# A change to a kernel

A Trainium2 kernel in raw Bass. Each change is traced through the code before it is run; then its result is given, and at the end why.

## The inputs

From the reference program:

~~~python
kernel_name = 'mk_prb_d4_jaxref_r8_1f27cb'
~~~

The reference program's inputs, by name, type and shape:

~~~text
L0_attn_hidden_states: float32 [8, 256, 128]
L0_attn_Wq: float32 [128, 128]
L0_attn_Wk: float32 [128, 128]
L0_attn_Wv: float32 [128, 128]
L0_attn_Wlr: float32 [32, 128]
L0_attn_Wg: float32 [128, 128]
L0_attn_Wo: float32 [128, 128]
L0_attn_cq: float32 [128, 4]
L0_attn_ck: float32 [128, 4]
L0_attn_cv: float32 [128, 4]
L0_attn_W_in_init: float32 [1, 4, 16, 8]
L0_attn_W_out_init: float32 [1, 4, 16, 8]
L0_attn_ln_g: float32 [8]
L0_attn_ln_b: float32 [8]
L0_ffn_ternary_weight: int32 [128, 128]
L0_ffn_bias: float32 [128]
L0_ffn_act_scale: float32 []
L1_attn_W_DQ: float32 [64, 8]
L1_attn_W_UQ: float32 [8, 64]
L1_attn_W_DKV: float32 [128, 8]
L1_attn_W_UKV: float32 [16, 128]
L1_attn_W_QR: float32 [64, 8]
L1_attn_W_KR: float32 [64, 8]
L1_attn_W_O: float32 [8, 8]
L1_attn_q_norm_w: float32 [8]
L1_attn_k_norm_w: float32 [8]
L1_ffn_gate_w: float32 [8, 128]
L1_ffn_expert_w1: float32 [8, 128, 256]
L1_ffn_expert_w2: float32 [8, 256, 128]
L1_ffn_ln_gamma: float32 [128]
L1_ffn_ln_beta: float32 [128]
L2_attn_wq: float32 [128, 128]
L2_attn_wk: float32 [128, 128]
L2_attn_wv: float32 [128, 128]
L2_attn_wo: float32 [128, 128]
L2_attn_bo: float32 [128]
L2_ffn_Wg: float32 [16, 128]
L2_ffn_bg: float32 [16]
L2_ffn_Wgu: float32 [16, 128, 256]
L2_ffn_bgu: float32 [16, 256]
L2_ffn_Wd: float32 [16, 128, 128]
L2_ffn_bd: float32 [16, 128]
L3_attn_g1: float32 [128]
L3_attn_b1: float32 [128]
L3_attn_Wa: float32 [128, 128]
L3_attn_ba: float32 [128]
L3_attn_Wb: float32 [128, 128]
L3_attn_bb: float32 [128]
L3_attn_Wc: float32 [128, 128]
L3_attn_bc: float32 [128]
L3_attn_g2: float32 [128]
L3_attn_b2: float32 [128]
L3_attn_W1: float32 [128, 512]
L3_attn_bm1: float32 [512]
L3_attn_W2: float32 [512, 128]
L3_attn_bm2: float32 [128]
L3_ffn_w_gate: float32 [352, 128]
L3_ffn_w_up: float32 [352, 128]
L3_ffn_w_down: float32 [128, 352]
~~~

## The kernel

This version passes the check below. Parts that the changes do not touch are left out, as marked.

~~~python
import math
from contextlib import ExitStack
import concourse.bass as bass
from concourse import mybir
ALU = mybir.AluOpType
ACT = mybir.ActivationFunctionType
AX = mybir.AxisListType
F32 = mybir.dt.float32
BF16 = mybir.dt.bfloat16
F32R = mybir.dt.float32r
I32 = mybir.dt.int32
B, L, D = 8, 256, 128
H = 16
HD = D // H
P = 128
NT = B * L // P
TPB = L // P
N = B * L
CH = 512
NC = N // CH
TPC = CH // P
LN_EPS = 1e-5
def rep(ap, axis, n):
    shape = list(ap.shape)
    return ap.unsqueeze(axis).to_broadcast(shape[:axis] + [n] + shape[axis:])
# ... lines 26 to 31 left out
class Order:
    def __init__(self, engine, semaphore):
        self.engine, self.semaphore, self.base, self.turn, self.count = engine, semaphore, 0, 0, 0
    def mark(self, instruction):
        self.count += 1
        return instruction.then_inc(self.semaphore, 1)
    def settle(self):
        self.engine.wait_ge(self.semaphore, self.turn + (self.base + self.count))
    def then(self, instruction):
        self.mark(instruction)
        self.settle()
    def enter(self, i, per_turn):
        self.base, self.count, self.turn, self.per_turn = self.base + self.count, 0, i * per_turn, per_turn
    def leave(self, turns):
        assert self.count == self.per_turn, (self.count, self.per_turn)
        self.base, self.count, self.turn = self.base + turns * self.per_turn, 0, 0
# ... lines 48 to 51 left out
        self.xn = self.keep("xn", [P, NT, D])
        self.xnT = self.keep("xnT", [D, N])
        self.eye = self.keep("eye", [P, P])
# ... lines 55 to 58 left out
    def sem(self, name):
        self.sems.append(self.nc.alloc_semaphore(name=name))
        return self.sems[-1]
# ... lines 62 to 65 left out
class Loads:
    def __init__(self, core, local, stage, items):
        self.tensors = {name: local.enter_context(core.nc.sbuf_tensor(f"{stage}_{name}", shape, F32)) for name, shape, _ in items}
        self.items, self.loaded = items, core.sem(f"{stage}_loads")
    def issue(self, sp):
        for name, shape, view in self.items:
            out = self.tensors[name]
            sp.dma_start(out[:, :, :] if len(shape) == 3 else out[:, :], view).then_inc(self.loaded, 16)
    def wait(self, engine):
        engine.wait_ge(self.loaded, 16 * len(self.items))
    def __getitem__(self, name):
        return self.tensors[name]
def load_x(core, x_dram, fast):
    nc, loaded = core.nc, core.sem("x_loaded")
    pool_done = core.sem("x_pool_done")
    with nc.Block() as block:
# ... lines 82 to 90 left out
        def _(pool):
# ... lines 92 to 95 left out
            for eye in (core.eye, core.eye16):
                order.mark(nc.gpsimd.affine_select(
                    out=eye[:, :], in_=eye[:, :], compare_op=ALU.not_equal, fill=1.0,
                    base=0, pattern=[[-1, P]], channel_multiplier=1))
            order.settle()
            order.then(nc.gpsimd.memset(core.head_of[:, :], 1.0))
            for sign, base in ((1, 0), (-1, HD - 1)):
# ... lines 103 to 114 stand in the diff
        eps_col = sb("eps_col", [P, 1])
        turned = [local.enter_context(nc.psum_tensor(f"{name}_turned{i}", [P, CH], F32)) for i in range(2)]
        dve_order = core.sem(f"{name}_dve_order")
# ... lines 118 to 121 left out
        turned_taken = core.sem(f"{name}_turned_taken")
        with nc.Block() as block:
# ... lines 124 to 128 left out
            def _(pool):
                for z in zero:
                    z.zero()
            @block.vector
# ... lines 133 to 141 stand in the diff
                dve.wait_ge(std_ready, 1)
                order.then(nc.vector.reciprocal(rstd[:, :], std[:, :]))
                for t in range(NT):
                    nc.vector.tensor_scalar(dst[:, t, :], src[:, t, :], mean_var[:, t, 0:1], rstd[:, t:t + 1],
                                            ALU.subtract, ALU.mult).then_inc(normed, 1)
# ... lines 147 to 180 left out
class Fast:
    def __init__(self, core, local, weights_dram, taps_dram, w_in_dram, w_out_dram, g_dram, b_dram):
        def sb(n, shape, dtype=F32):
            return local.enter_context(core.nc.sbuf_tensor(f"l0_{n}", shape, dtype))
        self.core, self.weights_dram = core, weights_dram
        self.taps_dram, self.first_drams, self.affine_drams = taps_dram, (w_in_dram, w_out_dram), (g_dram, b_dram)
        self.zeroed, self.weights_in, self.consts_in = core.sem("l0_zeroed"), core.sem("l0_weights_in"), core.sem("l0_consts_in")
        self.firsts_in, self.cleared = core.sem("l0_firsts_in"), core.sem("l0_cleared")
        self.weights = sb("weights", [D, SLOTS, 48])
# ... lines 190 to 192 left out
        self.rows = [sb(f"rows{j}", [P, NCK, B, 2, CK]) for j in range(3)]
# ... lines 194 to 208 left out
    def issue(self, sp):
        for h in range(H):
            own = slice(h * HD, (h + 1) * HD)
            sp.dma_start(self.taps[own, :, :], self.taps_dram[h].rearrange("(j d) t -> d j t", d=HD)).then_inc(self.consts_in, 16)
        for h in range(H):
            own = slice(h * HD, (h + 1) * HD)
            for j, dram in enumerate(self.first_drams):
                sp.dma_start(self.first[own, j, :], dram[h].rearrange("i d -> d i"), allow_slow_non_contiguous=True).then_inc(self.firsts_in, 16)
        for dst, src in zip((self.ln_g, self.ln_b), self.affine_drams):
            sp.dma_start(dst[:, :], src).then_inc(self.firsts_in, 16)
# ... lines 219 to 227 left out
        order.then(pool.affine_select(out=self.norm_back[:, :, :], in_=self.norm_back[:, :, :], compare_op=ALU.not_equal, fill=1.0,
                                      base=0, pattern=[[-H, B], [-1, H], [0, HD]], channel_multiplier=1))
# ... lines 230 to 238 left out
        order.then(pool.affine_select(out=self.token_sel[:, :, :, :], in_=self.token_sel[:, :, :, :], compare_op=ALU.not_equal,
                                      fill=1.0, base=0, pattern=[[-64, 2], [-1, HH], [-HH, 8]], channel_multiplier=1))
        for half in (4, 2, 1):
# ... lines 242 to 246 left out
        order.then(pool.affine_select(out=self.later[:, :], in_=self.later[:, :], compare_op=ALU.is_gt, fill=0.0,
                                      base=0, pattern=[[-1, P]], channel_multiplier=1))
# ... lines 249 to 252 left out
        for j, weights in enumerate((self.w_in, self.w_out)):
# ... lines 254 to 257 left out
        for half in range(2):
# ... lines 259 to 266 left out
def l0_project(core, fast):
# ... lines 268 to 270 left out
    with ExitStack() as local:
        def sb(n, shape):
            return local.enter_context(nc.sbuf_tensor(f"l0p_{n}", shape, F32))
# ... lines 274 to 293 left out
        with nc.Block() as block:
# ... lines 295 to 310 left out
            def _(pe):
                def project(j):
                    weights = fast.project[:, j, :, :].rearrange("p h d -> p (h d)")
# ... lines 314 to 486 left out
        def sb(n, shape):
            return local.enter_context(nc.sbuf_tensor(f"l0s_{n}", shape, F32))
        def ps(n, shape=(P, CH)):
            return local.enter_context(nc.psum_tensor(f"l0s_{n}_ps", list(shape), F32))
        def pair(n, shape):
            return [sb(f"{n}{i}", shape) for i in range(2)]
# ... lines 493 to 505 left out
        turned = pair("turned", [P, 2, P])
        scale, inv, bias = sb("scale", [P, 1]), sb("inv", [P, 1]), sb("bias", [P, D])
        level, spare, mean, square = sb("level", [P, P]), sb("spare", [P, P]), sb("mean", [P, H]), sb("square", [P, H, HD])
# ... lines 509 to 517 left out
        def sem(n):
            return core.sem(f"l0s_{n}")
        drawn = sem("drawn")
        scored, down, exped, ready = ({n: sem(f"{n}_{x}") for n in SETS} for x in ("scored", "down", "exped", "ready"))
# ... lines 522 to 791 left out
        def sb(n, shape, dtype=F32):
            return local.enter_context(nc.sbuf_tensor(f"l0f_{n}", shape, dtype))
        def ps(n, shape):
            return local.enter_context(nc.psum_tensor(f"l0f_{n}", shape, F32))
# ... lines 796 to 799 left out
        gated = sb("gated", [D, N])
        heads = ps("heads", [D, BANKS, PER_BANK, 2, 4, CK])
        gate_ps = [ps(f"gate{i}", [D, CH]) for i in range(2)]
        result = [ps(f"result{i}", [P, TPC, D]) for i in range(2)]
# ... lines 804 to 920 left out
        def sb(n, shape, dtype=F32):
            return local.enter_context(core.nc.sbuf_tensor(f"{stage}r_{n}", shape, dtype))
        self.core, self.experts, self.choices = core, experts, choices
# ... lines 924 to 926 left out
        self.xn = self.sent[0][:, :, 0:D]
        self.rows = sb("rows", [P, self.tiles, columns])
        self.ranks, self.carry = sb("ranks", [P, experts]), sb("carry", [P, experts, NT])
        self.before, self.all = sb("before", [P, P]), sb("all", [P, P])
# ... lines 931 to 933 left out
        self.best, self.spare = sb("best", [P, NT]), sb("spare", [P, NT, experts])
# ... lines 935 to 946 left out
        self.loaded = [core.sem(f"{stage}r_loaded{c}") for c in range(NC)]
    def zero(self):
        pool = self.core.nc.gpsimd
        pool.memset(self.rows[:, :, :], 0.0).then_inc(self.blank, 1)
        pool.wait_ge(self.blank, 1)
        pool.iota(self.rows[:, :, D:D + 1].bitcast(I32), [[P, self.tiles], [1, 1]], base=N * self.choices,
                  channel_multiplier=1).then_inc(self.blank, 1)
        for i in range(self.choices):
            pool.iota(self.sent[i][:, :, D:D + 1].bitcast(I32), [[P, NT], [1, 1]], base=i * N, channel_multiplier=1)
        for e in range(self.experts):
            pool.memset(self.ranks[:, e:e + 1], float(self.experts - e))
        for j in range(self.tiles):
            pool.memset(self.tile_at[:, j:j + 1], float(j * P))
        pool.memset(self.one[:, :], 1.0)
        pool.memset(self.all[:, :], 1.0)
        pool.memset(self.before[:, :], 1.0)
        pool.memset(self.carry[:, :, :], 1.0).then_inc(self.drawn, 1)
        pool.wait_ge(self.drawn, 1)
        pool.memset(self.carry[:, :, 0:1], 0.0)
        pool.affine_select(out=self.before[:, :], in_=self.before[:, :], compare_op=ALU.is_gt, fill=0.0, base=0,
                           pattern=[[1, P]], channel_multiplier=-1).then_inc(self.drawn, 1)
    def issue(self, sp):
        sp.wait_ge(self.blank, 2)
        sp.dma_start(self.rows_dram.rearrange("(t p) d -> p t d", p=P), self.rows[:, :, :]).then_inc(self.blanked, 16)
# ... lines 971 to 1034 left out
        rows = self.rows_dram.rearrange("(t p) d -> p t d", p=P)
# ... lines 1036 to 1053 left out
        def sb(n, shape, dtype=F32):
            return local.enter_context(core.nc.sbuf_tensor(f"l1_{n}", shape, dtype))
# ... lines 1056 to 1073 left out
        def sb(n, shape, dtype=F32):
            return local.enter_context(nc.sbuf_tensor(f"l1p_{n}", shape, dtype))
        def ps(n, shape):
            return local.enter_context(nc.psum_tensor(f"l1p_{n}", shape, F32))
        left, right = ([loads[n] for n in names] for names in (("dq", "dkv", "kr"), ("uq", "ukv", "qr")))
        maps = sb("maps", [D, 4, HD])
        wide = sb("wide", [D, 4 * D + E1])
        gain = loads["gain"]
# ... lines 1082 to 1090 left out
        turned = [ps(f"turned{i}", [P, CH]) for i in range(2)]
# ... lines 1092 to 1100 left out
        turned_made, turned_taken = core.sem("l1p_turned_made"), core.sem("l1p_turned_taken")
# ... lines 1102 to 1261 left out
        def sb(n, shape, dtype=F32):
            return local.enter_context(nc.sbuf_tensor(f"l1a_{n}", shape, dtype))
        def ps(n, shape):
            return local.enter_context(nc.psum_tensor(f"l1a_{n}", shape, F32))
# ... lines 1266 to 1269 left out
        weights = [sb(f"weights{i}", [P, CH]) for i in range(2)]
# ... lines 1271 to 1274 left out
        part = sb("part", [P, TPB, D])
# ... lines 1276 to 1292 left out
        earlier, totals = (out_ps[:, :, :].rearrange("p t d -> p (t d)")[:, i * NT * E1:(i + 1) * NT * E1] for i in range(2))
# ... lines 1294 to 1456 left out
                def finish(b):
                    dve.wait_ge(out_made, (b + 1) * 2)
                    order.then(nc.vector.reciprocal(rsum[:, :, :], out_ps[:, :, D:D + H]))
                    for tile in range(TPB):
                        order.mark(nc.vector.tensor_tensor(part[:, tile, :].rearrange("p (h o) -> p h o", o=HD),
                                                           out_ps[:, tile, 0:D].rearrange("p (h o) -> p h o", o=HD),
                                                           rep(rsum[:, tile, :], 2, HD), ALU.mult))
                    order.settle()
                    rows = core.x[:, bass.ds(b * TPB, TPB), :]
                    order.then(nc.vector.tensor_tensor(rows, rows, part[:, :, :], ALU.add))
# ... lines 1467 to 1497 left out
        def sb(n, shape):
            return local.enter_context(core.nc.sbuf_tensor(f"l1e_{n}", shape, F32))
# ... lines 1500 to 1514 left out
    def wait(self, pe, j):
        if j == 0:
            pe.wait_ge(self.w_in, 32 * self.HELD)
        elif j >= self.HELD:
            pe.wait_ge(self.later_in[j - self.HELD], 32)
def l1_experts(core, lat, route, experts):
# ... lines 1521 to 1523 left out
    with ExitStack() as local:
        def sb(n, shape, dtype=F32):
            return local.enter_context(nc.sbuf_tensor(f"l1e_{n}", shape, dtype))
        def ps(n, shape):
            return local.enter_context(nc.psum_tensor(f"l1e_{n}", shape, F32))
# ... lines 1529 to 1532 left out
        prob, share, scale = sb("prob", [P, NT]), sb("share", [P, NT]), sb("scale", [P, NT])
        done, mixed = sb("done", [P, T, D]), sb("mixed", [P, NT, D])
        stats, mean_var = sb("stats", [P, NT, 6]), sb("mean_var", [P, NT, 2])
        rstd, minus, eps_col = sb("rstd", [P, NT]), sb("minus", [P, NT]), sb("eps_col", [P, 1])
        turned, up, down = ([ps(f"{n}{i}", [P, CH]) for i in range(2)] for n in ("turned", "up", "down"))
# ... lines 1538 to 1540 left out
        turned_made, turned_taken = core.sem("l1e_turned_made"), core.sem("l1e_turned_taken")
        upped, bent = core.sem("l1e_upped"), core.sem("l1e_bent")
        downed, down_taken = core.sem("l1e_downed"), core.sem("l1e_down_taken")
# ... lines 1544 to 1548 left out
        with nc.Block() as block:
# ... lines 1550 to 1602 left out
            def _(act):
# ... lines 1604 to 1615 left out
                for t in range(BY_ACT):
                    nc.scalar.activation(mixed[:, t, :], mixed[:, t, :], ACT.Identity, bias=minus[:, t:t + 1],
                                         scale=rstd[:, t:t + 1]).then_inc(act_normed, 1)
# ... lines 1619 to 1672 left out
ALPHA, CLAMP = 1.702, 7.0
KV = D + H
class Linear:
    def __init__(self, core, local):
        def sb(n, shape, dtype=F32):
            return local.enter_context(core.nc.sbuf_tensor(f"l2_{n}", shape, dtype))
# ... lines 1679 to 1682 left out
class Gated:
    HELD = 20
    def __init__(self, core, local, tiles, wgu_dram, wd_dram):
        def sb(n, shape, dtype=F32):
            return local.enter_context(core.nc.sbuf_tensor(f"l2e_{n}", shape, dtype))
        self.drams = wgu_dram, wd_dram
        self.wgu, self.wd = sb("wgu", [D, self.HELD, 2 * F2]), sb("wd", [F2, self.HELD, D])
        self.index, self.half = sb("index", [P, 1], I32), sb("half", [P, 2])
# ... lines 1691 to 1700 left out
    def wait(self, pe, j):
        if j == 0:
            pe.wait_ge(self.w_in, 32 * self.HELD)
        elif j >= self.HELD:
            pe.wait_ge(self.later_in[j - self.HELD], 32)
def l2_loads(core, local, wq, wkvr, wo, bo, bg, bgu, bd):
    return Loads(core, local, "l2a", [
        ("wq", [D, D], wq), ("wkvr", [D, KVR], wkvr), ("wo", [D, D], wo), ("bo", [P, D], bo.partition_broadcast(P)),
        ("bg", [P, E2], bg.partition_broadcast(P)), ("bgu", [F2, E2, 2], bgu), ("bd", [E2, D], bd)])
def l2_attention(core, lin, loads, route, gated, four):
# ... lines 1711 to 1717 stand in the diff
        wq, wkvr, wo, bo, bg, bgu, bd = (loads[n] for n in ("wq", "wkvr", "wo", "bo", "bg", "bgu", "bd"))
        k = sb("k", [P, NT, D])
        v = sb("v", [P, NT, D + 1])
        low, low_k = ([sb(f"{n}{i}", [P, CH]) for i in range(2)] for n in ("low", "low_k"))
# ... lines 1722 to 1730 left out
        with ExitStack() as first_half, nc.Block() as block:
# ... lines 1732 to 1736 left out
            def _(sp):
                sp.wait_ge(route.tiled, 1)
                for j in range(Gated.HELD // 2):
                    gated.load(sp, route, j)
            @block.gpsimd
            def _(pool):
                nc.gpsimd.iota(gated.index[:, :], [[1, 1]], base=0, channel_multiplier=1).then_inc(indexed, 1)
# ... lines 1744 to 1749 stand in the diff
            @block.tensor
            def _(pe):
                loads.wait(pe)
# ... lines 1753 to 1763 left out
                def sums(b):
# ... lines 1765 to 1866 left out
        with ExitStack() as second_half, nc.Block() as block:
            def ps(n, shape):
                return second_half.enter_context(nc.psum_tensor(f"l2b_{n}", shape, F32))
            attended = [ps(f"attended{i}", [P, TPB, KV]) for i in range(2)]
            turned = [ps(f"turned{i}", [D, L]) for i in range(2)]
            result = [ps(f"result{i}", [P, TPB, D]) for i in range(2)]
# ... lines 1873 to 1878 left out
            order_sem = core.sem("l2b_dve_order")
            attended_made, mean_ready, turned_made, turned_taken, result_made, added = (
# ... lines 1881 to 1938 left out
            def _(act):
                def keep_shares(c):
                    act.wait_ge(share_turned, c + 1)
                    nc.scalar.copy(shareT[:, c * CH:(c + 1) * CH], side[c % 2][0:E2, :]).then_inc(share_kept, 1)
# ... lines 1943 to 1945 left out
                for b in range(B):
                    act.wait_ge(turned_made, b + 1)
                    nc.scalar.copy(meanT[b % 2][:, :], turned[b % 2][:, :]).then_inc(turned_taken, 1)
                    if 1 <= b < NC:
# ... lines 1950 to 1956 stand in the diff
                    nc.vector.tensor_tensor(rows, rows, result[b % 2][:, :, :], ALU.add).then_inc(added, 1)
                for b in range(B):
# ... lines 1959 to 1968 left out
                    if b == 0:
                        dve.wait_ge(bias_chosen, 1)
                        chosen = side[1][:, F2:F2 + 2 * T].rearrange("p (j t) -> p j t", j=2)
                        nc.vector.tensor_scalar_mul(gated.bias[:, 0, :], chosen[:, 0, :], ALPHA).then_inc(bias_ready, 1)
# ... lines 1973 to 1983 stand in the diff
    with ExitStack() as local:
        def sb(n, shape, dtype=F32):
            return local.enter_context(nc.sbuf_tensor(f"l2e_{n}", shape, dtype))
        def ps(n, shape):
            return local.enter_context(nc.psum_tensor(f"l2e_{n}", shape, F32))
        rowsT = [sb(f"rowsT{i}", [D, P]) for i in range(3)]
        bent, lift, hidden = ([sb(f"{n}{i}", [F2, P]) for i in range(2)] for n in ("bent", "lift", "hidden"))
        done = sb("done", [P, T, D])
        mixed = [sb(f"mixed{i}", [P, NT, D]) for i in range(2)]
        turned, gate_ps, up_ps, down = ([ps(f"{n}{i}", [P, CH]) for i in range(2)] for n in ("turned", "gate_ps", "up_ps", "down"))
        dve_order = core.sem("l2e_dve_order")
        turned_made, turned_taken = core.sem("l2e_turned_made"), core.sem("l2e_turned_taken")
        gate_made, up_made, bent_in, lifted, made_hidden = (core.sem(f"l2e_{n}") for n in ("gate_made", "up_made", "bent_in", "lifted", "made_hidden"))
        downed, down_taken = core.sem("l2e_downed"), core.sem("l2e_down_taken")
        with nc.Block() as block:
            @block.sync
            def _(sp):
# ... lines 2001 to 2006 stand in the diff
                for j in range(T):
                    pool.wait_ge(down_taken, j + 1)
                    route.return_rows(done, j)
# ... lines 2010 to 2043 left out
            def _(act):
                for j in range(T):
# ... lines 2046 to 2048 left out
                    nc.scalar.activation(bent[j % 2][:, :], gate_ps[j % 2][:, 0:P], ACT.Silu, bias=gated.bias[:, 0, j:j + 1],
                                         scale=ALPHA).then_inc(bent_in, 1)
# ... lines 2051 to 2054 left out
            def _(dve):
# ... lines 2056 to 2061 left out
                def take_down(j):
                    route.wait_rows(dve, j)
                    dve.wait_ge(downed, j + 1)
                    nc.vector.tensor_scalar(done[:, j, :], down[j % 2][:, 0:P], route.rows[:, j, D + 1:D + 2], None,
                                            ALU.mult).then_inc(down_taken, 1)
# ... lines 2067 to 2069 left out
                for j in range(T):
# ... lines 2071 to 2074 left out
                    if j >= 2:
                        dve.wait_ge(downed, j - 1)
                    nc.vector.scalar_tensor_tensor(hidden[j % 2][:, :], bent[j % 2][:, :], TOP, lift[j % 2][:, :],
                                                   ALU.min, ALU.mult).then_inc(made_hidden, 1)
# ... lines 2079 to 2089 stand in the diff
BLK = 16
KT3 = 3
WIDTHS = [P, P, W3 - 2 * P]
XB, HB = D // BLK, W3 // BLK
# ... lines 2094 to 2099 left out
EXPONENT = 0x7F800000
BELOW_ONE = 1.0 - 2.0 ** -24
GRAIN = 0.75 * 2.0 ** 23
def fp4_scales(nc, order, source, scale, inv):
    order.then(nc.vector.tensor_reduce(scale, source, AX.X, ALU.max, apply_absolute_value=True))
    order.then(nc.vector.tensor_scalar(scale, scale, 1.0 / 6.0, 1e-12, ALU.mult, ALU.max))
    order.then(nc.vector.reciprocal(inv, scale))
    order.then(nc.vector.tensor_scalar_mul(inv, inv, BELOW_ONE))
def fp4_levels(nc, order, source, inv, level, grain, last=True):
    order.then(nc.vector.tensor_tensor(level, source, inv, ALU.mult))
    order.then(nc.vector.tensor_scalar(grain.bitcast(I32), level.bitcast(I32), EXPONENT, None, ALU.bitwise_and))
    order.then(nc.vector.tensor_scalar(grain, grain, 1.0, GRAIN, ALU.max, ALU.mult))
    order.then(nc.vector.tensor_tensor(level, level, grain, ALU.add))
    if last:
        order.then(nc.vector.tensor_tensor(level, level, grain, ALU.subtract))
class Four:
    def __init__(self, core, local, w_gate_dram, w_up_dram, w_down_dram):
        def sb(n, shape, dtype=F32):
            return local.enter_context(core.nc.sbuf_tensor(f"l3q_{n}", shape, dtype))
        self.core, self.drams = core, (w_gate_dram, w_up_dram, w_down_dram)
        self.weights = sb("weights", [P, WB, BLK])
        self.wlevel, self.wgrain = sb("wlevel", [P, WB, BLK]), sb("wgrain", [P, WB, BLK])
# ... lines 2122 to 2128 stand in the diff
            return local.enter_context(core.nc.sbuf_tensor(f"l3q_{n}", shape, dtype))
        self.gate_upT, self.downT = sb("gate_upT", [D, 2 * W3]), sb("downT", [P, KT3, D])
        self.xlevel, self.xgrain = sb("xlevel", [P, NT * XB, BLK]), sb("xgrain", [P, NT * XB, BLK])
        self.xscale, self.xinv = sb("xscale", [P, NT * XB]), sb("xinv", [P, NT * XB])
        self.silu, self.up = ([sb(f"{n}{b}", [P, TPB, W3]) for b in range(B)] for n in ("silu", "up"))
        self.turned, self.taken = core.sem("l3q_turned"), core.sem("l3q_taken")
    def issue(self, sp):
        sp.wait_ge(self.zeroed, 1)
        for part, src in zip(self.rows, self.drams):
            for k, width in enumerate(WIDTHS):
                sp.dma_start(part[0:width, k * XB:(k + 1) * XB, :].rearrange("p b e -> p (b e)"),
                             src[k * P:k * P + width, :]).then_inc(self.loaded, 16)
# ... lines 2141 to 2163 stand in the diff
            for k, width in enumerate(WIDTHS):
                last = nc.tensor.transpose(bank[:, k * P:k * P + width], part[0:width, k * XB:(k + 1) * XB, :].rearrange("p b e -> p (b e)"),
                                           eye[0:width, 0:width])
            last.then_inc(self.turned, 1)
        flat = self.down_rows.rearrange("p b e -> p (b e)")
        for k, width in enumerate(WIDTHS):
            last = nc.tensor.transpose(banks[2][0:width, k * P:(k + 1) * P], flat[:, k * P:k * P + width], eye[:, :])
        last.then_inc(self.turned, 1)
    def take(self, act, banks):
        nc = self.core.nc
        for i in range(2):
            act.wait_ge(self.turned, i + 1)
            nc.scalar.copy(self.gate_upT[:, i * W3:(i + 1) * W3], banks[i][:, 0:W3]).then_inc(self.taken, 1)
        act.wait_ge(self.turned, 3)
        nc.scalar.copy(self.downT[:, 0:2, :].rearrange("p k d -> p (k d)"), banks[2][:, 0:2 * P]).then_inc(self.taken, 1)
        nc.scalar.copy(self.downT[0:WIDTHS[2], 2, :], banks[2][0:WIDTHS[2], 2 * P:3 * P]).then_inc(self.taken, 1)
def l3_norms(core, inner, hT, loads, norms, four):
    nc = core.nc
# ... lines 2182 to 2192 stand in the diff
        with nc.Block() as block:
            @block.sync
            def _(sp):
                for load in loads:
                    load.issue(sp)
            @block.vector
            def _(dve):
# ... lines 2200 to 2217 stand in the diff
                for t in range(NT):
                    nc.vector.tensor_scalar(inner[:, t, :], core.x[:, t, :], mean_var[:, t, 0:1], both[:, t:t + 1],
                                            ALU.subtract, ALU.mult).then_inc(normed, 1)
            @block.scalar
            def _(act):
                four.take(act, banks)
                act.wait_ge(var_ready, 1)
                nc.scalar.activation(std[:, :], mean_var[:, :, 1], ACT.Sqrt, bias=eps_col[:, :]).then_inc(std_ready, 1)
                act.wait_ge(left_ready, 1)
                nc.scalar.activation(left[:, :], left[:, :], ACT.Sqrt, bias=eps_col[:, :]).then_inc(left_rooted, 1)
                loads[0].wait(act)
                for c in range(NC):
                    act.wait_ge(turned_ready, c + 1)
                    nc.scalar.activation(hT[:, c * CH:(c + 1) * CH], turned[c % 2][:, :], ACT.Identity, bias=norms[:, 1:2],
                                         scale=norms[:, 0:1]).then_inc(turned_taken, 1)
# ... lines 2233 to 2238 stand in the diff
                    for j in range(TPC):
                        t = c * TPC + j
                        pe.wait_ge(normed, t + 1)
                        last = nc.tensor.transpose(turned[c % 2][:, j * P:(j + 1) * P], inner[:, t, :], core.eye[:, :])
                    last.then_inc(turned_ready, 1)
def l3_recurrence(core, hT, y, loads, four):
    nc = core.nc
    HALF = NT * XB // 2
    with ExitStack() as local:
        def sb(n, shape, dtype=F32):
            return local.enter_context(nc.sbuf_tensor(f"l3r_{n}", shape, dtype))
# ... lines 2250 to 2253 left out
        gate_ps, up_ps = (local.enter_context(nc.psum_tensor(f"l3r_{n}", [P, TPB, CH], F32)) for n in ("gate", "up"))
        pre = [bank[:, i, :] for bank in (gate_ps, up_ps) for i in range(2)]
        x_turn = local.enter_context(nc.psum_tensor("l3r_x_turn", [D, L], F32))
        turned = [local.enter_context(nc.psum_tensor(f"l3r_turned{i}", [P, TPC, D], F32)) for i in range(2)]
        made, bent = core.sem("l3r_made"), core.sem("l3r_bent")
        dve_order, scanned = core.sem("l3r_dve_order"), core.sem("l3r_scanned")
        turned_made, turned_taken = core.sem("l3r_turned_made"), core.sem("l3r_turned_taken")
        x_leveled, x_ready, x_turned, x_taken, gated, kept = (
            core.sem(f"l3r_{n}") for n in ("x_leveled", "x_ready", "x_turned", "x_taken", "gated", "kept"))
        STEPS = 3 * NC
        with nc.Block() as block:
# ... lines 2265 to 2316 left out
            def _(act):
# ... lines 2318 to 2326 left out
                for b in range(B):
                    if b + 1 < B:
                        if b >= 1:
                            act.wait_ge(gated, 2 * b)
                        take_input(b + 1)
                    for t in range(TPB):
                        act.wait_ge(gated, 2 * b + t + 1)
                        nc.scalar.activation(four.silu[b][:, t, :], gate_ps[:, t, 0:W3], ACT.Silu)
                        nc.scalar.copy(four.up[b][:, t, :], up_ps[:, t, 0:W3]).then_inc(kept, 1)
            @block.vector
            def _(dve):
# ... lines 2338 to 2343 stand in the diff
                    fp4_levels(nc, order, source, rep(four.xinv[:, part], 2, BLK), level, grain, last=False)
                    nc.vector.tensor_tensor(level, level, grain, ALU.subtract).then_inc(x_leveled, 1)
                for c in range(NC):
                    cols = slice(c * CH, (c + 1) * CH)
                    dve.wait_ge(bent, 3 * (c + 1))
                    a, b, gate = abc[:, 0, cols], abc[:, 1, cols], abc[:, 2, cols]
                    order.then(nc.vector.scalar_tensor_tensor(b, a, 1.0, b, ALU.subtract, ALU.mult))
                    for s in range(CH // L):
                        part = slice(c * CH + s * L, c * CH + (s + 1) * L)
                        order.mark(nc.vector.tensor_tensor_scan(state[:, part], abc[:, 0, part], abc[:, 1, part], 0.0,
                                                                ALU.mult, ALU.subtract))
# ... lines 2355 to 2363 stand in the diff
        def sb(n, shape, dtype=F32):
            return local.enter_context(nc.sbuf_tensor(f"l3t_{n}", shape, dtype))
        def pair(n, shape):
            return [sb(f"{n}{i}", shape) for i in range(2)]
        def ps(n, shape):
            return local.enter_context(nc.psum_tensor(f"l3t_{n}", shape, F32))
        w1, w2, bias1, bias2 = (loads[n] for n in ("w1", "w2", "bias1", "bias2"))
# ... lines 2371 to 2383 stand in the diff
            @block.sync
            def _(sp):
                view = out_dram.rearrange("b (s p) d -> p (b s) d", p=P)
                for b in range(B):
                    rows = slice(b * TPB, (b + 1) * TPB)
                    sp.wait_ge(whole, b + 1)
                    sp.dma_start(view[:, rows, :], core.x[:, rows, :]).then_inc(stored, 16)
# ... lines 2391 to 2400 stand in the diff
                        pool.wait_ge(h_turned, b - 1)
                    nc.gpsimd.tensor_tensor(h4[b % 2][:, :, :].rearrange("p t (k e) -> p (t k) e", e=BLK), level[b % 2][:, :, :],
                                            rep(scale[b % 2][:, :], 2, BLK), ALU.mult).then_inc(h_ready, 1)
            @block.tensor
            def _(pe):
                loads.wait(pe)
# ... lines 2407 to 2413 left out
                def descend(c):
# ... lines 2415 to 2421 left out
                    last.then_inc(downed, 1)
                def turn_hidden(b):
                    pe.wait_ge(h_ready, b + 1)
                    if b:
                        pe.wait_ge(h_taken, 2 * b)
                    for t in range(TPB):
                        for k, width in enumerate(WIDTHS):
# ... lines 2429 to 2441 stand in the diff
                    if c + 1 < NC:
                        climb(c + 1)
# ... lines 2444 to 2450 left out
            def _(act):
# ... lines 2452 to 2468 left out
                for b in range(NC, B):
                    take_hidden(b)
# ... lines 2471 to 2480 stand in the diff
                def finish(b):
# ... lines 2482 to 2499 stand in the diff
    return [nc.dram_tensor(f"{stage}_{n}", shape, F32, kind="Internal").ap()
            for n, shape in (("rows", (tiles * P, columns)), ("done", (choices * N + tiles * P, D)))]
def build(nc, io, out_dram):
    with ExitStack() as stack:
        core = Core(nc, stack)
# ... lines 2505 to 2512 left out
        with ExitStack() as local:
# ... lines 2514 to 2516 left out
            loads = l1_loads(core, local, io["l1_dq"], io["l1_uq"], io["l1_dkv"], io["l1_ukv"], io["l1_kr"], io["l1_qr"],
# ... lines 2518 to 2523 left out
        with ExitStack() as last:
            four = Four(core, last, io["l3_w_gate"], io["l3_w_up"], io["l3_w_down"])
            with ExitStack() as local:
                lin = Linear(core, local)
                tiles = 2 * NT + E2 - 1
# ... lines 2529 to 2537 stand in the diff
            four.enter(last)
            norms = loads[0]["norms"]
            inner, y = (last.enter_context(nc.sbuf_tensor(f"l3_{n}", [P, NT, D], F32)) for n in ("inner", "y"))
# ... lines 2541 to 2547 stand in the diff
    g = {k: np.asarray(v) for k, v in inputs.items()}
    out = {"x": g["L0_attn_hidden_states"]}
# ... lines 2550 to 2598 left out
~~~

## The check

Each version is built for the chip and then run in the instruction-level simulator with its race detector on. The run must end, and the outputs must be finite and agree with the reference within bounds. A version can fail by a data race, a semaphore race, a deadlock, NaN or inf, wrong values, a read of memory that it has not written, or a refusal by the build. The simulator fills memory that was never written with NaN and refuses most reads of bytes that still belong to an earlier tile.

## Change 1, to the kernel above

~~~diff
--- before.py
+++ after.py
@@ -103,12 +103,12 @@
                 order.then(nc.gpsimd.affine_select(
                     out=core.head_of[:, :], in_=core.head_of[:, :], compare_op=ALU.is_ge, fill=0.0,
                     base=base, pattern=[[-sign * HD, H]], channel_multiplier=sign))
-def layer_norm(core, name, src, dst, dstT, eps, gain=None, shift=None, ready=None, loads=(), zero=()):
+def layer_norm(core, name, src, dst, dstT, eps, gain=None, shift=None, ready=None, loads=(), zero=(), made_stats=None):
     nc = core.nc
     with ExitStack() as local:
         def sb(n, shape, dtype=F32):
             return local.enter_context(nc.sbuf_tensor(f"{name}_{n}", shape, dtype))
-        stats = sb("stats", [P, NT, 6])
+        stats = made_stats if made_stats is not None else sb("stats", [P, NT, 6])
         mean_var = sb("mean_var", [P, NT, 2])
         std = sb("std", [P, NT])
         rstd = sb("rstd", [P, NT])
@@ -133,9 +133,10 @@
             def _(dve):
                 order = Order(dve, dve_order)
                 order.mark(nc.vector.memset(eps_col[:, :], eps))
-                for t in range(NT):
-                    order.mark(nc.vector.bn_stats(stats[:, t, :], src[:, t, :]))
-                order.settle()
+                if made_stats is None:
+                    for t in range(NT):
+                        order.mark(nc.vector.bn_stats(stats[:, t, :], src[:, t, :]))
+                    order.settle()
                 for t in range(NT):
                     last = nc.vector.bn_aggr(mean_var[:, t, :], stats[:, t, :])
                     order.mark(last) if t < NT - 1 else last.then_inc(var_ready, 1)
@@ -1711,7 +1712,7 @@
     nc = core.nc
     EPS = 1e-6
     T = route.tiles
-    EARLY = 9
+    EARLY = 7
     with ExitStack() as local:
         def sb(n, shape, dtype=F32):
             return local.enter_context(nc.sbuf_tensor(f"l2a_{n}", shape, dtype))
@@ -1744,6 +1745,7 @@
                 nc.gpsimd.memset(v[:, :, D:D + 1], 1.0).then_inc(ones_in, 1)
                 loads.wait(pool)
                 nc.gpsimd.tensor_tensor(core.x[:, :, :], core.x[:, :, :], rep(bo[:, :], 1, NT), ALU.add).then_inc(biased, 1)
+                four.zero()
                 pool.wait_ge(shared, 2)
                 route.spread_rows(0, range(NT))
                 route.spread_rows(1, range(EARLY))
@@ -1950,7 +1952,7 @@
                         keep_shares(b)
             @block.vector
             def _(dve):
-                order, weights_order = Order(dve, order_sem), Order(dve, four.w_order)
+                order = Order(dve, order_sem)
                 def finish(b):
                     dve.wait_ge(result_made, b + 1)
                     rows = core.x[:, b * TPB:(b + 1) * TPB, :]
@@ -1973,11 +1975,9 @@
                         nc.vector.tensor_scalar_add(gated.bias[:, 1, :], chosen[:, 1, :], 1.0).then_inc(bias_ready, 1)
                     if b >= 2:
                         finish(b - 2)
-                    if b < 6:
-                        four.round_part(dve, weights_order, b)
                 finish(B - 2)
                 finish(B - 1)
-def l2_experts(core, route, gated):
+def l2_experts(core, route, gated, four):
     nc = core.nc
     TOP = ALPHA * CLAMP / (1.0 + math.exp(-ALPHA * CLAMP))
     T, HELD = route.tiles, Gated.HELD
@@ -2001,6 +2001,8 @@
                 for j in range(T - HELD):
                     sp.wait_ge(downed, j + 1)
                     gated.load(sp, route, j + HELD)
+                    if j == 4:
+                        four.issue(sp)
                 route.load_results(sp, mixed)
             @block.gpsimd
             def _(pool):
@@ -2079,11 +2081,14 @@
                     if j >= 1:
                         take_down(j - 1)
                 take_down(T - 1)
+                four.round_weights(dve, order)
                 for c in range(NC):
                     dve.wait_ge(route.loaded[c], 32)
                     rows = slice(c * TPC, (c + 1) * TPC)
                     for results in mixed:
                         order.then(nc.vector.tensor_tensor(core.x[:, rows, :], core.x[:, rows, :], results[:, rows, :], ALU.add))
+                    for t in range(c * TPC, (c + 1) * TPC):
+                        order.mark(nc.vector.bn_stats(four.x_stats[:, t, :], core.x[:, t, :]))
 F3 = 4 * D
 FK = F3 // P
 W3 = 352
@@ -2122,7 +2127,9 @@
         self.wscale, self.winv = sb("wscale", [P, WB]), sb("winv", [P, WB])
         self.rows = [self.weights[:, i * KT3 * XB:(i + 1) * KT3 * XB, :] for i in range(2)]
         self.down_rows = self.weights[:, 2 * KT3 * XB:, :]
-        self.loaded, self.zeroed, self.w_order = (core.sem(f"l3q_{n}") for n in ("loaded", "zeroed", "w_order"))
+        self.x_stats, self.y_stats = sb("x_stats", [P, NT, 6]), sb("y_stats", [P, NT, 6])
+        self.mean_var, self.rstd = sb("mean_var", [P, NT, 2]), sb("rstd", [P, NT])
+        self.loaded, self.zeroed = core.sem("l3q_loaded"), core.sem("l3q_zeroed")
     def enter(self, local):
         core = self.core
         def sb(n, shape, dtype=F32):
@@ -2141,23 +2148,15 @@
         sp.dma_start(self.down_rows.rearrange("p b e -> p (b e)"), self.drams[2]).then_inc(self.loaded, 16)
     def zero(self):
         self.core.nc.gpsimd.memset(self.weights[:, :, :], 0.0).then_inc(self.zeroed, 1)
-    def round_part(self, dve, order, part):
+    def round_weights(self, dve, order):
         nc, weights, level, grain = self.core.nc, self.weights[:, :, :], self.wlevel[:, :, :], self.wgrain[:, :, :]
         scale, inv = self.wscale[:, :], self.winv[:, :]
-        if part == 0:
-            dve.wait_ge(self.loaded, 16 * 7)
-            fp4_scales(nc, order, weights, scale, inv)
-        elif part == 1:
-            order.then(nc.vector.tensor_tensor(level, weights, rep(inv, 2, BLK), ALU.mult))
-        elif part == 2:
-            order.then(nc.vector.tensor_scalar(grain.bitcast(I32), level.bitcast(I32), EXPONENT, None, ALU.bitwise_and))
-            order.then(nc.vector.tensor_scalar(grain, grain, 1.0, GRAIN, ALU.max, ALU.mult))
-        elif part == 3:
-            order.then(nc.vector.tensor_tensor(level, level, grain, ALU.add))
-        elif part == 4:
-            order.then(nc.vector.tensor_tensor(level, level, grain, ALU.subtract))
-        else:
-            order.then(nc.vector.tensor_tensor(weights, level, rep(scale, 2, BLK), ALU.mult))
+        dve.wait_ge(self.loaded, 16 * 7)
+        fp4_scales(nc, order, weights, scale, inv)
+        fp4_levels(nc, order, weights, rep(inv, 2, BLK), level, grain)
+        order.then(nc.vector.tensor_tensor(weights, level, rep(scale, 2, BLK), ALU.mult))
+    def join(self, b):
+        return self.core.nc.vector.tensor_tensor(self.up[b][:, :, :], self.silu[b][:, :, :], self.up[b][:, :, :], ALU.mult)
     def turn(self, pe, banks):
         nc, eye = self.core.nc, self.core.eye
         for bank, part in zip(banks, self.rows):
@@ -2182,11 +2181,12 @@
     with ExitStack() as local:
         def sb(n, shape, dtype=F32):
             return local.enter_context(nc.sbuf_tensor(f"l3a_{n}", shape, dtype))
-        stats, mean_var = sb("stats", [P, NT, 6]), sb("mean_var", [P, NT, 2])
-        std, rstd, left, both = (sb(n, [P, NT]) for n in ("std", "rstd", "left", "both"))
+        mean_var, rstd = four.mean_var, four.rstd
+        std, left, both = (sb(n, [P, NT]) for n in ("std", "left", "both"))
         eps_col = sb("eps_col", [P, 1])
         turned = [local.enter_context(nc.psum_tensor(f"l3a_turned{i}", [P, CH], F32)) for i in range(2)]
         banks = [local.enter_context(nc.psum_tensor(f"l3a_weights{i}", [P, CH], F32)) for i in range(3)]
+        spare = local.enter_context(nc.psum_tensor("l3a_spare", [P, CH], F32))
         (dve_order, var_ready, std_ready, left_ready, left_rooted, normed, turned_ready, turned_taken) = (
             core.sem(f"l3a_{n}") for n in ("dve_order", "var_ready", "std_ready", "left_ready", "left_rooted", "normed",
                                            "turned_ready", "turned_taken"))
@@ -2200,18 +2200,12 @@
                 order = Order(dve, dve_order)
                 order.mark(nc.vector.memset(eps_col[:, :], LN_EPS))
                 for t in range(NT):
-                    order.mark(nc.vector.bn_stats(stats[:, t, :], core.x[:, t, :]))
-                order.settle()
-                for t in range(NT):
-                    last = nc.vector.bn_aggr(mean_var[:, t, :], stats[:, t, :])
+                    last = nc.vector.bn_aggr(mean_var[:, t, :], four.x_stats[:, t, :])
                     order.mark(last) if t < NT - 1 else last.then_inc(var_ready, 1)
                 dve.wait_ge(std_ready, 1)
                 order.then(nc.vector.reciprocal(rstd[:, :], std[:, :]))
                 order.then(nc.vector.tensor_tensor(left[:, :], mean_var[:, :, 1], rstd[:, :], ALU.mult))
                 nc.vector.tensor_tensor(left[:, :], left[:, :], rstd[:, :], ALU.mult).then_inc(left_ready, 1)
-                for t in range(NT):
-                    order.mark(nc.vector.tensor_scalar(core.xn[:, t, :], core.x[:, t, :], mean_var[:, t, 0:1], rstd[:, t:t + 1],
-                                                       ALU.subtract, ALU.mult))
                 dve.wait_ge(left_rooted, 1)
                 order.then(nc.vector.reciprocal(both[:, :], left[:, :]))
                 order.then(nc.vector.tensor_tensor(both[:, :], both[:, :], rstd[:, :], ALU.mult))
@@ -2233,6 +2227,8 @@
             @block.tensor
             def _(pe):
                 four.turn(pe, banks)
+                for _ in range(2):
+                    nc.tensor.matmul(spare[:, :], core.eye[:, :], core.xnT[:, 0:CH], start=True, stop=True)
                 for c in range(NC):
                     if c >= 2:
                         pe.wait_ge(turned_taken, c - 1)
@@ -2338,6 +2334,10 @@
                 order = Order(dve, dve_order)
                 for half in range(2):
                     part = slice(half * HALF, (half + 1) * HALF)
+                    for t in range(half * NT // 2, (half + 1) * NT // 2):
+                        order.mark(nc.vector.tensor_scalar(core.xn[:, t, :], core.x[:, t, :], four.mean_var[:, t, 0:1],
+                                                           four.rstd[:, t:t + 1], ALU.subtract, ALU.mult))
+                    order.settle()
                     source = core.xn[:, half * NT // 2:(half + 1) * NT // 2, :].rearrange("p t (k e) -> p (t k) e", e=BLK)
                     level, grain = four.xlevel[:, part, :], four.xgrain[:, part, :]
                     fp4_scales(nc, order, source, four.xscale[:, part], four.xinv[:, part])
@@ -2355,9 +2355,14 @@
                     order.settle()
                     nc.vector.tensor_tensor(state[:, cols], state[:, cols], gate, ALU.mult).then_inc(scanned, 1)
                 for c in range(NC):
+                    dve.wait_ge(kept, 2 * (c + 1))
+                    four.join(c)
                     dve.wait_ge(turned_made, c + 1)
                     rows = slice(c * TPC, (c + 1) * TPC)
                     nc.vector.tensor_tensor(y[:, rows, :], core.xn[:, rows, :], turned[c % 2][:, :, :], ALU.add).then_inc(turned_taken, 1)
+                    dve.wait_ge(turned_taken, c + 1)
+                    for t in range(c * TPC, (c + 1) * TPC):
+                        nc.vector.bn_stats(four.y_stats[:, t, :], y[:, t, :])
 def l3_tail(core, hT, y, loads, four, out_dram):
     nc = core.nc
     with ExitStack() as local:
@@ -2371,13 +2376,13 @@
         hidden = pair("hidden", [P, FK, CH])
         level, grain = pair("level", [P, TPB * HB, BLK]), sb("grain", [P, TPB * HB, BLK])
         scale, inv = pair("scale", [P, TPB * HB]), sb("inv", [P, TPB * HB])
-        h, h4, h4T = sb("h", [P, TPB, W3]), pair("h4", [P, TPB, W3]), pair("h4T", [P, TPB, KT3, P])
+        h4, h4T = pair("h4", [P, TPB, W3]), pair("h4T", [P, TPB, KT3, P])
         UPS = 3
         up = [ps(f"up{i}", [P, CH]) for i in range(UPS)]
         down = [ps(f"down{i}", [P, TPC, D]) for i in range(2)]
-        turned, result = ps("turned", [P, TPB, TPC, P]), ps("result", [P, TPB, D])
+        turned, result = ps("turned", [P, TPB, TPC, P]), ps("result", [P, 2, TPB, D])
         dve_order, stored = core.sem("l3t_dve_order"), core.sem("x_stored")
-        upped, bent, downed, taken, added = (core.sem(f"l3t_{n}") for n in ("upped", "bent", "downed", "taken", "added"))
+        upped, bent, downed, taken = (core.sem(f"l3t_{n}") for n in ("upped", "bent", "downed", "taken"))
         leveled, h_ready, h_turned, h_taken, result_made, whole = (
             core.sem(f"l3t_{n}") for n in ("leveled", "h_ready", "h_turned", "h_taken", "result_made", "whole"))
         with nc.Block() as block:
@@ -2391,10 +2396,6 @@
                 sp.wait_ge(stored, 16 * B)
             @block.gpsimd
             def _(pool):
-                loads.wait(pool)
-                nc.gpsimd.tensor_tensor(y[:, :, :], y[:, :, :], rep(bias2[:, :], 1, NT), ALU.add).then_inc(added, 1)
-                pool.wait_ge(added, 1)
-                nc.gpsimd.tensor_tensor(core.x[:, :, :], core.x[:, :, :], y[:, :, :], ALU.add).then_inc(added, 1)
                 for b in range(B):
                     pool.wait_ge(leveled, b + 1)
                     if b >= 2:
@@ -2429,13 +2430,16 @@
                             last = nc.tensor.transpose(turned[0:width, t, k, :], h4[b % 2][:, t, k * P:k * P + width], core.eye[:, :])
                     last.then_inc(h_turned, 1)
                 def project(b):
-                    pe.wait_ge(h_taken, 2 * (b + 1))
-                    if b:
-                        pe.wait_ge(whole, b)
+                    if b >= 2:
+                        pe.wait_ge(whole, b - 1)
+                    sums = result[:, b % 2, :, :]
                     for t in range(TPB):
+                        nc.tensor.matmul(sums[:, t, :], core.eye[:, :], y[:, b * TPB + t, :], start=True, stop=False)
+                        nc.tensor.matmul(sums[:, t, :], core.eye[:, :], bias2[:, :], start=False, stop=False)
+                        pe.wait_ge(h_taken, 2 * (b + 1))
                         for k, width in enumerate(WIDTHS):
-                            last = nc.tensor.matmul(result[:, t, :], h4T[b % 2][0:width, t, k, :], four.downT[0:width, k, :],
-                                                    start=k == 0, stop=k == KT3 - 1)
+                            last = nc.tensor.matmul(sums[:, t, :], h4T[b % 2][0:width, t, k, :], four.downT[0:width, k, :],
+                                                    start=False, stop=k == KT3 - 1)
                     last.then_inc(result_made, 1)
                 climb(0)
                 for c in range(NC):
@@ -2471,10 +2475,7 @@
             @block.vector
             def _(dve):
                 order = Order(dve, dve_order)
-                blocks = h[:, :, :].rearrange("p t (k e) -> p (t k) e", e=BLK)
                 def take_down(c):
-                    if c == 0:
-                        dve.wait_ge(added, 2)
                     dve.wait_ge(downed, c + 1)
                     rows = core.x[:, c * TPC:(c + 1) * TPC, :]
                     nc.vector.tensor_tensor(rows, rows, down[c % 2][:, :, :], ALU.add).then_inc(taken, 1)
@@ -2482,18 +2483,22 @@
                     dve.wait_ge(result_made, b + 1)
                     dve.wait_ge(taken, b // 2 + 1)
                     rows = core.x[:, b * TPB:(b + 1) * TPB, :]
-                    nc.vector.tensor_tensor(rows, rows, result[:, :, :], ALU.add).then_inc(whole, 1)
+                    nc.vector.tensor_tensor(rows, rows, result[:, b % 2, :, :], ALU.add).then_inc(whole, 1)
+                finished = ((), (), (), (0,), (1,), (2,), (3, 4), (5,))
                 for b in range(B):
                     i = b % 2
-                    order.then(nc.vector.tensor_tensor(h[:, :, :], four.silu[b][:, :, :], four.up[b][:, :, :], ALU.mult))
-                    if 2 <= b < 2 + NC:
-                        take_down(b - 2)
+                    if b >= NC:
+                        order.then(four.join(b))
                     if b >= 2:
-                        finish(b - 2)
                         dve.wait_ge(h_ready, b - 1)
+                    blocks = four.up[b][:, :, :].rearrange("p t (k e) -> p (t k) e", e=BLK)
                     fp4_scales(nc, order, blocks, scale[i][:, :], inv[:, :])
                     fp4_levels(nc, order, blocks, rep(inv[:, :], 2, BLK), level[i][:, :, :], grain[:, :, :], last=False)
                     nc.vector.tensor_tensor(level[i][:, :, :], level[i][:, :, :], grain[:, :, :], ALU.subtract).then_inc(leveled, 1)
+                    if 2 <= b < 2 + NC:
+                        take_down(b - 2)
+                    for done in finished[b]:
+                        finish(done)
                 finish(B - 2)
                 finish(B - 1)
 def scratch(nc, stage, tiles, choices, columns):
@@ -2529,9 +2534,9 @@
                 route = Route(core, local, "l2", E2, 2, D + 2, scratch(nc, "l2", tiles, 2, D + 2))
                 gated = Gated(core, local, tiles, io["l2_wgu"], io["l2_wd"])
                 loads = l2_loads(core, local, io["l2_wq"], io["l2_wkvr"], io["l2_wo"], io["l2_bo"], io["l2_bg"], io["l2_bgu"], io["l2_bd"])
-                layer_norm(core, "l2_norm", core.x, route.xn, core.xnT, LN_EPS, loads=[loads, route, four], zero=[four, route])
+                layer_norm(core, "l2_norm", core.x, route.xn, core.xnT, LN_EPS, loads=[loads, route], zero=[route])
                 l2_attention(core, lin, loads, route, gated, four)
-                l2_experts(core, route, gated)
+                l2_experts(core, route, gated, four)
             core.next_layer()
             loads = l3_loads(core, last, io["l3_norms"], io["l3_w_abc"], io["l3_b_abc"], io["l3_w1"], io["l3_w2"],
                              io["l3_bm1"], io["l3_bm2"])
@@ -2541,7 +2546,7 @@
             hT = last.enter_context(nc.sbuf_tensor("l3_hT", [D, N], F32))
             l3_norms(core, inner, hT, loads, norms, four)
             l3_recurrence(core, hT, y, loads[1], four)
-            layer_norm(core, "l3_norm2", y, inner, hT, LN_EPS, gain=norms[:, 2:3], shift=norms[:, 3:4])
+            layer_norm(core, "l3_norm2", y, inner, hT, LN_EPS, gain=norms[:, 2:3], shift=norms[:, 3:4], made_stats=four.y_stats)
             l3_tail(core, hT, y, loads[2], four, out_dram)
 def lay_out(inputs):
     import numpy as np
~~~

### Trace

1. Hunks in order.
- `layer_norm` gains `made_stats`. It replaces `stats`, and skips both the `bn_stats` loop and its `settle`.
- `l2_attention`: `EARLY` goes 9 to 7, Pool runs `four.zero()`, and the DVE loses `weights_order` and `round_part`.
- `l2_experts`: SP runs `four.issue` at j == 4. The DVE runs `four.round_weights` and writes `four.x_stats`.
- `Four`: new `x_stats`, `y_stats`, `mean_var`, `rstd`; `w_order` is gone; new `round_weights` and `join`.
- `l3_norms`: reads `four.x_stats`, no longer writes `core.xn`, adds PSUM `spare` and two matmuls.
- `l3_recurrence`: the DVE makes `core.xn`, joins `up[0..3]`, and writes `y_stats`.
- `l3_tail`: `h` and `added` are gone. `result` becomes `[P, 2, TPB, D]`; `y` and `bias2` enter through PE; `project` waits on `whole` one block later; the `finished` table is new.
- `build`: argument lists.

2. `made_stats` path. Without the settle, does ScalarE read `eps_col` before its memset ends? The memset precedes the `bn_aggr` instructions on VectorE, and the last of those increments `var_ready`. The Trainium skill's PSUM page calls the VectorE queue strict FIFO. ScalarE already relies on this last `bn_aggr` for the other fifteen `mean_var` slices, which are likewise only marked. The `eps_col` read rests on the same increment, and the shorter distance changes no edge.

3. Weights load. `four.zero()` increments `zeroed` to 1 in `l2_attention`, and `issue` begins with `sp.wait_ge(self.zeroed, 1)`. T = 32 + E2 - 1, so T - HELD is at least 12 and j == 4 is reached. DMA count: 3 + 3 + 1 = 7, so `loaded` ends at 112, which equals `16 * 7`. The DMAs follow the zeroing, so `round_weights` also follows it. Its arithmetic is that of the old six parts, each step through `order.then`. `four.turn` reads the weights one block later. This closes.

4. `EARLY`. `spread_rows(1, range(EARLY))` shrinks to 7 tiles. The counterpart loop and its counts are in left-out lines, so nothing is concluded there.

5. `x_stats`. For c = 0, the two adds settle, then four `bn_stats` are marked. The next `order.then` waits for those marks. For c = 3 the marks for t = 12..15 have no later wait. The reader is `bn_aggr` in the next block. Old code wrote `y` in the last recurrence instruction and read it by `bn_stats` in the following block, with no wait on VectorE. The block boundary therefore carries such an edge in the checked version.

6. `l3_norms`. PSUM: `turned` 2 + `banks` 3 + `spare` 1 = 6 banks of 8. `spare` takes [128, 512] fp32, exactly one bank. `core.xnT` was filled by `l2_norm`, and `core.eye` by `load_x`. Both matmuls are on PE, nobody reads `spare`, and `start=True` touches only its own bank. `rstd` is made by `order.then(reciprocal)` before its readers.

7. `l3_recurrence`, `core.xn`. Half 0 covers t = 0..7 and half 1 covers t = 8..15, each settled before `fp4_scales`. The sources `four.mean_var` and `four.rstd` come from the earlier block. The `y` adds later read all sixteen tiles, by then settled. This closes.

8. `join(c)`. For c = 0 the wait is kept >= 2. ScalarE increments `kept` once per t, after `silu` and `up`, so 2 means b = 0 is complete. For c = 3 the wait is 8, meaning b = 3. Could PE wait for `turned_taken` before producing `gated`? The PE body is left out, so no cycle is shown. The `y` statistics wait for `turned_taken` c + 1, incremented by the add itself, so that read is settled.

9. Tail arithmetic. Old: x + (y + bias2) + down + h-part. New: `result` starts with eye.T @ y, adds eye.T @ bias2, then three k matmuls. `bias2` is [P, D], as its old use through `rep(..., 1, NT)` shows. `loads.wait(pe)` covers it. The first matmul has start=True, the others False. The start of t = 1 clears bits of the whole bank, but the t = 0 group has ended by then, and data is not cleared. The values come out right.

10. `finished` table. finish(0) at b = 3 needs taken 1, met at b = 2. finish(2) at b = 5 needs taken 2, met at b = 3. finish(4) at b = 6 needs taken 3, met at b = 4. finish(6) and finish(7) need taken 4, met at b = 5. project(4) needs whole 3, i.e. finish(2), after leveling 5. Leveling 5 needs h_ready 4, which is Pool's block 3 and depends on h_turned 2. No cycle appears in the printed lines; the exact PE interleaving is partly left out.

11. Level buffers. `level[i]` is rewritten at b after `h_ready` b - 1, so Pool's read of block b - 2 has ended. `up[b]` for b < 4 was joined in the recurrence; for b >= 4 it is joined by `order.then`. This closes.

12. PSUM `result`. Bytes per partition: 2 * 2 * 128 * 4 = 2048, one bank for both halves. Tail banks: `up` 3, `down` 2, `turned` 2, `result` 1 = 8, so the halves do share a bank. Is anything keeping PE out of it while VectorE reads? Old: `pe.wait_ge(whole, b)` before project(b), so finish(b - 1) had ended. New: `pe.wait_ge(whole, b - 1)`, so only finish(b - 2) has.

13. Middle trip. project(4) waits for whole >= 3, i.e. finish(2) at the DVE's b = 5. It may then write columns 0..255. finish(3) at b = 6 waits `result_made` >= 4 and `taken` >= 2, then reads columns 256..511. project(4) also waits for `h_taken` 10, but only after its first two matmuls, and no VectorE wait before finish(3) requires project(4) to be over: `h_ready` >= 5 covers Pool's block 4 only.

14. Last trip. project(7) waits for whole >= 6, i.e. finish(5) at b = 7. finish(6) reads half 0 once `result_made` reaches 7. The eye and bias matmuls of project(7) write half 1, without waiting for `h_taken` 16. `result_made` 7 comes from project(6), just before, so the two engines may be in the bank together. Same-slot reuse is safe (project(6) waits for finish(4)), but by address only.

15. The Trainium skill's PSUM page says that a TensorE write and a VectorE access to one bank and quadrant collide even at disjoint columns, and that guarding must be by bank and quadrant. Both accesses span all 128 partitions, so no quadrant separates them. The pair is unordered.

16. Weighing. The bytes are right and the handshakes count correctly. The fault is the split of one bank into two halves with `whole` relaxed by one block. The unseen PE bodies in steps 8 and 10 remain smaller risks of deadlock. The doubt left is whether the check treats disjoint columns of one bank as a conflict on this schedule. The forecast is a PSUM bank conflict between `project(b + 1)` and `finish(b)`.

Verdict before the run: it fails with a data race (chance of passing: 35 in 100).

### Result

The version failed with a data race.

~~~text
PsumBankConflict: PSUM bank conflict (core 0): DVE READ(l3t_result) and the earlier PE WRITE(l3t_result) both use PSUM bank 7, partitions 0-31, and nothing orders them: the earlier instruction is PE instruction #3956 and engine DVE is only synchronized with PE instructions through #3948.
Prior Instruction I-12053 :  PE Matmult out=[dt.float32@l3t_result_set+256:[[512, 128], [1, 128]]] in=[dt.float32@l3m_bias2_set:[[128, 128], [1, 128]], dt.float32@eye_set:[[128, 128], [1, 128]]] start_tensor_calc=False stop_tensor_calc=False tile_size=(128, 128) tile_position=(0, 0) 
Current Instruction I-12373 : DVE TensorTensor wait:S[l3t_taken]>=1 out=[dt.float32@x_sb_set:[[2048, 128], [1, 256]]] in=[dt.float32@x_sb_set:[[2048, 128], [1, 256]], dt.float32@l3t_result_set:[[512, 128], [1, 256]]] op=AluOpType.add  update:S[l3t_whole]++1
~~~

## Trying a fix

Steps 12 to 15 found this fault. PE #3956 is the `bias2` matmul of `project(1)`, writing `l3t_result+256`; the DVE read is `finish(0)`, with `l3t_taken` >= 1. Both use bank 7, and the DVE is ordered only behind PE #3948. `project(b)` must again wait for `finish(b - 1)`.

~~~diff
--- before.py
+++ after.py
@@ -2431,6 +2431,6 @@
                     last.then_inc(h_turned, 1)
                 def project(b):
-                    if b >= 2:
-                        pe.wait_ge(whole, b - 1)
+                    if b:
+                        pe.wait_ge(whole, b)
                     sums = result[:, b % 2, :, :]
                     for t in range(TPB):
~~~

With `whole` at b, every read of `result` ends before the next project touches bank 7; no bank is added. The new risk is a cycle: `finish(b - 1)` now follows `take_down(b)` for b = 1 to 3, so `descend(b)` must precede `project(b)`. For b = 1 the message shows it: `downed` 2 was met through #3948, before #3956. Later trips likely keep that order. A hidden second fault remains possible. Chance of passing: 83 in 100.

The patched version passed the check.

The run confirms that waiting for `whole` at `b` orders bank 7 with no deadlock; the patched version was not run on a chip. It cures the fault, but gives up overlapping `project(b)` with `finish(b - 1)`, so the halves no longer work as a double buffer. The wait, or another order between `project(b)` and `finish(b - 1)`, is needed while both halves lie in bank 7. Halves in separate banks would also serve, but step 12 counts all 8 banks as taken, so another tensor would have to give one up. "Later trips likely keep that order" guessed at left-out PE lines.

## Why change 1 failed

The deciding rule is that TensorE and VectorE must be ordered by bank and quadrant, whatever columns they touch. It stands in the message and in the Trainium skill's PSUM page. Before the change, `pe.wait_ge(whole, b)` kept each project behind the previous finish. That page measured an overlapping TensorE write and VectorE read as an error with wrong data, so the kernel can also fail on a chip when the two overlap in time.

The trace in hindsight. The forecast was right. Step 12 decided it: 2048 bytes put both halves in one bank, and the `whole` wait was relaxed by a block. Steps 13 and 14 traced later trips; the run stopped at the general pair of step 16. One wording in step 14 is false for tile 1: "The eye and bias matmuls of project(7) write half 1, without waiting for `h_taken` 16"; only tile 0's two matmuls precede that wait. The result settles step 16's doubt about disjoint columns. Steps 4, 8 and 10 rested partly on left-out lines; the patched version's simulator pass shows no deadlock there, since it keeps those lines.

To carry over. When one PSUM tensor is split into ping-pong halves and a semaphore wait is relaxed by a turn, compute whether the two halves share a bank. If they share a bank and a 32-partition quadrant, TensorE writes to one half must still be ordered against VectorE or ScalarE accesses to the other.
